# A change to a kernel

A Trainium2 kernel in raw Bass for eight cores. Each change is traced through the code before it is run; then its result is given, and at the end why.

## The inputs

From the reference program:

~~~python
kernel_name = 'mk_prb_d1_jaxref_1024_d5003a'
def setup_inputs(seed: int = 0):
    np.random.seed(seed)
    _w = jnp.asarray
    def _L0_attn_setup():
        import jax, jax.numpy as jnp
        import numpy as np
        N_HEAD = 16
        GAMMA_MIN = 0.9
        GAMMA_MAX = 0.999
        GN_EPS = 1e-05
        def _gammas(n_head):
            lo = float(np.log(1.0 - GAMMA_MAX))
            hi = float(np.log(1.0 - GAMMA_MIN))
            return 1.0 - jnp.exp(jnp.linspace(lo, hi, n_head, dtype=jnp.float32))
        key = jax.random.key(seed)
        ks = jax.random.split(key, 5)
        B, T, C = (2, 2048, 1024)
        scale = 0.02
        return {'x': jax.random.normal(ks[0], (B, T, C), dtype=jnp.float32), 'wq': jax.random.normal(ks[1], (C, C), dtype=jnp.float32) * scale, 'wk': jax.random.normal(ks[2], (C, C), dtype=jnp.float32) * scale, 'wv': jax.random.normal(ks[3], (C, C), dtype=jnp.float32) * scale, 'wo': jax.random.normal(ks[4], (C, C), dtype=jnp.float32) * scale, 'gn_w': jnp.ones((C,), dtype=jnp.float32), 'gn_b': jnp.zeros((C,), dtype=jnp.float32)}
    _L0_attn_in = _L0_attn_setup()
    def _L0_ffn_setup():
        import jax, jax.numpy as jnp
        import numpy as np
        DIM = 1024
        HIDDEN = 3072
        SCALE = 1.0 / 127.0
        def _dequant(w_int, dtype):
            return w_int.astype(dtype) * jnp.asarray(SCALE, dtype)
        key = jax.random.key(seed)
        k_x, k_g, k_u, k_d = jax.random.split(key, 4)
        x = jax.random.normal(k_x, (4, 2048, DIM), dtype=jnp.float32)
        w_gate = jax.random.randint(k_g, (HIDDEN, DIM), -127, 128, dtype=jnp.int32)
        w_up = jax.random.randint(k_u, (HIDDEN, DIM), -127, 128, dtype=jnp.int32)
        w_down = jax.random.randint(k_d, (DIM, HIDDEN), -127, 128, dtype=jnp.int32)
        return {'x': x, 'w_gate': w_gate, 'w_up': w_up, 'w_down': w_down}
    _L0_ffn_in = _L0_ffn_setup()
    _d = {
        "L0_attn_x": _L0_attn_in["x"],
        "L0_attn_wq": _L0_attn_in["wq"],
        "L0_attn_wk": _L0_attn_in["wk"],
        "L0_attn_wv": _L0_attn_in["wv"],
        "L0_attn_wo": _L0_attn_in["wo"],
        "L0_attn_gn_w": _L0_attn_in["gn_w"],
        "L0_attn_gn_b": _L0_attn_in["gn_b"],
        "L0_ffn_w_gate": _L0_ffn_in["w_gate"],
        "L0_ffn_w_up": _L0_ffn_in["w_up"],
        "L0_ffn_w_down": _L0_ffn_in["w_down"],
    }
    _x0 = _d["L0_attn_x"]
    _d["L0_attn_x"] = jax.random.normal(jax.random.fold_in(jax.random.key(seed), 1), (32, 2048, 1024), dtype=_x0.dtype)
    del _x0
    return _d
~~~

## The kernel

This version passes the check below.

~~~python
import numpy as np
import ml_dtypes
from contextlib import ExitStack
import concourse.bass as bass
import concourse.mybir as mybir
from concourse.bass_utils import run_bass_kernel_spmd
F32 = mybir.dt.float32
BF16 = mybir.dt.bfloat16
I32 = mybir.dt.int32
AF = mybir.ActivationFunctionType
ALU = mybir.AluOpType
B, T, C, H, D, FF = 32, 2048, 1024, 16, 64, 3072
NCORES = 8
NSEQ = B // NCORES
CT = 512
NCH = T // CT
NPAIR = H // 2
NFM = FF // 128
R = 14
NA, NGU, ND = 12, NFM, 16
PER_CHUNK = NGU + ND
PER_SEQ = NA + NCH * PER_CHUNK
LN_EPS = 1e-5
GN_EPS = 1e-5
INV127 = 1.0 / 127.0
X0_BEFORE_UNIT = {4: 4, 6: 5, 8: 6, 10: 7}
X0_BEFORE_GU = {0: 8, 1: 9, 2: 10, 3: 11, 8: 12, 9: 13, 10: 14, 11: 15}
def ln_steps(n, k):
    if n == 0:
        return {0: (0,), 1: (1,), 3: (2,), 5: (3,)}.get(k, ())
    return {0: (0, 1), 1: (2, 3)}.get(k, ())
def make_consts():
    lo = float(np.log(1.0 - 0.999))
    hi = float(np.log(1.0 - 0.9))
    lin = np.linspace(lo, hi, H, dtype=np.float32)
    g = 1.0 - np.exp(lin.astype(np.float64))
    i = np.arange(128, dtype=np.float64)
    qdec = np.zeros((128, NPAIR * 128), dtype=np.float32)
    vdec = np.zeros((128, H), dtype=np.float32)
    g128 = np.zeros((128, NPAIR), dtype=np.float32)
    for h in range(H):
        rows = slice(64 * (h % 2), 64 * (h % 2) + 64)
        cols = slice(128 * (h // 2), 128 * (h // 2) + 128)
        qdec[rows, cols] = g[h] ** i
        vdec[:, h] = g[h] ** (-i)
        g128[rows, h // 2] = g[h] ** 128
    mask = np.triu(np.ones((128, 128), dtype=np.float32))
    avg = np.kron(np.eye(2), np.full((64, 64), 1.0 / 64.0)).astype(np.float32)
    ident = np.eye(128, dtype=np.float32).astype(ml_dtypes.bfloat16)
    epsb = np.full((128, 1), LN_EPS, dtype=np.float32)
    return dict(qdec=qdec, vdec=vdec, g128=g128, mask=mask, avg=avg, ident=ident,
                epsb=epsb)
def square_units(wT):
    v = wT.reshape(2, 4, 128, 2, 512)
    return np.ascontiguousarray(v.transpose(3, 0, 2, 1, 4)).reshape(4, 128, 2048)
def paired_units(aT, bT):
    n = aT.shape[1] // 128
    v = np.stack([aT, bT]).reshape(2, 8, 128, n, 128)
    return np.ascontiguousarray(v.transpose(3, 2, 0, 1, 4)).reshape(n, 128, 2048)
def down_units(wT):
    v = wT.reshape(6, 4, 128, 2, 512)
    return np.ascontiguousarray(v.transpose(3, 0, 2, 1, 4)).reshape(12, 128, 2048)
def value_order(n):
    if n == 0:
        return (0, 2, 4, 6, 1, 3, 5, 7)
    return range(0 if n % NCH == 0 else 6, 8)
class Group:
    def __init__(self, index, bank, rank, free):
        self.index, self.bank, self.rank, self.free = index, bank, rank, free
def plan_groups():
    table, down = {}, {}
    evicted = {"a": 0, "v": 0, "o": 0}
    turn = {0: 0, 3: 0}
    freed = {b: None for b in range(8)}
    def put(key, first_bank, by):
        bank = first_bank + turn[first_bank] % 3
        turn[first_bank] += 1
        evicted[by] += 1
        table[key] = Group(len(table), bank, evicted[by], freed[bank])
        freed[bank] = (by, evicted[by])
    for mt in range(4):
        for half in range(2):
            put(("XT", 0, mt, half), 0, "av"[half])
    for s in range(NSEQ):
        for c in range(NCH):
            n = NCH * s + c
            turns_x = s == 0 and c + 1 < NCH
            for i in value_order(n):
                put(("V", n, i), 0, "v")
            for k in range(11):
                if k < 8:
                    put(("Q", n, k), 0, "v")
                elif c + 1 < NCH:
                    put(("V", n + 1, 2 * k - 16), 0, "v")
                else:
                    put(("G", NCH * s, k - 8), 0, "a")
                if s == 0 and 1 <= k <= 8:
                    put(("T", n, k - 1), 0, "a")
                if k < 8:
                    put(("K", n, k), 0, "a")
                elif c + 1 < NCH:
                    put(("V", n + 1, 2 * k - 15), 0, "v")
                else:
                    put(("U", NCH * s, k - 8), 0, "v")
                if turns_x and 2 <= k < 10:
                    put(("XT", n + 1, (k - 2) // 2, k % 2), 0, "a")
        freed[3] = freed[4] = ("s", 16 * NCH * (s + 1))
        freed[5] = ("y", 8 * NCH * (s + 1) - 1)
        freed[6] = ("y", 8 * NCH * (s + 1))
        freed[7] = ("gn", s + 1)
        for c in range(NCH):
            n = NCH * s + c
            mine = 0 if c % 2 == 0 else 3
            for fm in range(3 if c == 0 else 0, NFM):
                put(("G", n, fm), mine, "a")
                put(("U", n, fm), mine, "v")
            for ch in range(2):
                banks = (3, 4, 5, 6) if (c + ch) % 2 == 0 else (7, 0, 1, 2)
                down[(n, ch)] = (banks, [freed[b] for b in banks])
                for b in banks:
                    evicted["o"] += 1
                    freed[b] = ("o", evicted["o"])
    return table, down
def build_nc():
    nc = bass.Bass("TRN2", target_bir_lowering=False)
    dram = {}
    for nm, shp, dt in (("x", [NSEQ, T, C], F32), ("w_a", [NA, 128, 2048], F32),
                        ("w_gu", [NGU, 128, 2048], I32), ("w_dn", [12, 128, 2048], I32),
                        ("w_o", [4, 128, 2048], F32), ("gnw", [128, NPAIR], F32),
                        ("gnb", [128, NPAIR], F32), ("qdec", [128, NPAIR * 128], F32),
                        ("vdec", [128, H], F32), ("g128", [128, NPAIR], F32),
                        ("mask", [128, 128], F32), ("avg", [128, 128], F32),
                        ("ident", [128, 128], BF16), ("epsb", [128, 1], F32)):
        dram[nm] = nc.dram_tensor(nm, shp, dt, kind="ExternalInput").ap()
    dram["out"] = nc.dram_tensor("out", [NSEQ, T, C], F32, kind="ExternalOutput").ap()
    s_w = nc.dram_tensor("s_w", [NA + PER_CHUNK, 128, 2048], BF16, kind="Internal").ap()
    with ExitStack() as ctx:
        def S(name, shape, dt):
            return ctx.enter_context(nc.sbuf_tensor("sb_" + name, shape, dt))
        def sem(name):
            return ctx.enter_context(nc.semaphore(name))
        xnT = S("xnT", [128, NCH * 4096], BF16)
        yT = S("yT", [128, NPAIR * T], BF16)
        h = S("h", [128, NFM * 512], BF16)
        ring = [S(f"ring{i}", [128, 2048], BF16) for i in range(R)]
        xl = [S(f"xl{i}", [128, C], F32) for i in range(2)]
        xr = [S(f"xr{i}", [128, C], F32) for i in range(4)]
        xm = [S(f"xm{i}", [128, C], BF16) for i in range(4)]
        vb_odd = S("vb_odd", [128, 4096], BF16)
        W = S("W", [128, NPAIR * 256], F32)
        Sb = S("Sb", [128, 512], BF16)
        silu2 = S("silu2", [128, 1024], BF16)
        qdec = S("qdec", [128, NPAIR * 128], F32)
        vdec = S("vdec", [128, H], F32)
        g128 = S("g128", [128, NPAIR], F32)
        mask = S("mask", [128, 128], F32)
        avg = S("avg", [128, 128], F32)
        ident = S("ident", [128, 128], BF16)
        epsb = S("epsb", [128, 1], F32)
        gnw = S("gnw", [128, NPAIR], F32)
        gnb = S("gnb", [128, NPAIR], F32)
        lnst = S("lnst", [128, 4 * 20], F32)
        gst = S("gst", [128, NPAIR * 24], F32)
        gmv = S("gmv", [128, NPAIR * 2], F32)
        gsm = S("gsm", [128, 64], F32)
        pb = [ctx.enter_context(nc.psum_tensor(f"pb{i}", [128, 512], F32))
              for i in range(8)]
        x0 = [xl[0], xl[1], xr[0], xr[1], xr[2], xr[3]]
        vb = [h[:, 0:4096], vb_odd[:, 0:4096]]
        qs = [h[:, 4096 + 512 * i:4096 + 512 * (i + 1)] for i in range(4)]
        ks = [h[:, 6144 + 512 * i:6144 + 512 * (i + 1)] for i in range(3)]
        ktm = [h[:, 7680 + 512 * i:7680 + 512 * (i + 1)] for i in range(3)]
        ss = [h[:, 9216 + 1024 * i:9216 + 1024 * (i + 1)] for i in range(3)]
        d_c0, d_c1, d_c2, d_qdec = sem("d_c0"), sem("d_c1"), sem("d_c2"), sem("d_qdec")
        d_qkv, d_fin = sem("d_qkv"), sem("d_fin")
        d_x0 = [sem(f"d_x0_{i}") for i in range(6)]
        d_first = [sem(f"d_first{i}") for i in range(NA)]
        d_ring = [sem(f"d_ring{i}") for i in range(R)]
        d_gu = [sem(f"d_gu{i}") for i in range(6)]
        d_dn = [sem(f"d_dn{i}") for i in range(4)]
        d_xl = [sem(f"d_xl{i}") for i in range(2)]
        d_xr = [sem(f"d_xr{i}") for i in range(4)]
        d_kt = [sem(f"d_kt{i}") for i in range(3)]
        d_xt = [sem(f"d_xt{i}") for i in range(4)]
        d_out = [sem(f"d_out{i}") for i in range(4)]
        p_grp, p_s, p_p, p_y, p_d, p_gn = (sem("p_" + x) for x in
                                           ("grp", "s", "p", "y", "d", "gn"))
        a_ev, a_y, a_sb, a_rt, a_ln, a_gn = (sem("a_" + x) for x in
                                             ("ev", "y", "sb", "rt", "ln", "gn"))
        v_ev, v_s, v_w, v_o, v_zero = (sem("v_" + x) for x in ("ev", "s", "w", "o", "zero"))
        v_st, v_lv, v_lr, v_ln = (sem("v_" + x) for x in ("st", "lv", "lr", "ln"))
        v_gs, v_gc, v_gv, v_gn, v_yn = (sem("v_" + x) for x in ("gs", "gc", "gv", "gn", "yn"))
        table, down = plan_groups()
        by_name = {"a": a_ev, "v": v_ev, "o": v_o, "s": v_s, "y": a_y, "gn": v_gn}
        def unit_a(s, a):
            return PER_SEQ * s + a
        def unit_gu(n, fm):
            return PER_SEQ * (n // NCH) + NA + PER_CHUNK * (n % NCH) + fm
        def unit_d(n, ch, j):
            return unit_gu(n, NGU + 8 * ch + j)
        def turned_by_dma(n, k):
            return (3 if k % 3 < 2 else 2) * (n - NCH) + k // 3 + 1
        def arrived(e, u):
            if u < NA:
                e.wait_ge(d_first[u], 16)
            else:
                e.wait_ge(d_ring[u % R], 16 * (u // R + (1 if u % R >= NA else 0)))
        def half_done(n, ch):
            return 35 * (2 * n + ch)
        def xn_tile(n, kc, a, b):
            o = 4096 * (n % NCH) + 512 * kc
            return xnT[:, o + a:o + b]
        def four(ap):
            return ap.rearrange("p (j t) -> p j t", j=4)
        def each_of_four(ap, w):
            return ap.rearrange("p (j t) -> p j t", j=1).to_broadcast([128, 4, w])
        def sync_program(e):
            for t, nm in ((ident, "ident"), (epsb, "epsb")):
                e.dma_start(out=t[:], in_=dram[nm]).then_inc(d_c0, 16)
            e.wait_ge(d_first[3], 16)
            for t, nm in ((gnw, "gnw"), (gnb, "gnb"), (avg, "avg")):
                e.dma_start(out=t[:], in_=dram[nm]).then_inc(d_c2, 16)
            def released(u):
                s, r = u // PER_SEQ, u % PER_SEQ
                if r < 4:
                    e.wait_ge(p_grp, table[("V", NCH * s + 3, 7)].index + 1)
                elif r < NA:
                    e.wait_ge(p_grp, table[("K", NCH * s + 3, r - 4)].index + 1)
                else:
                    n, f = NCH * s + (r - NA) // PER_CHUNK, (r - NA) % PER_CHUNK
                    if f < NGU:
                        e.wait_ge(p_grp, table[("U", n, f)].index + 1)
                    else:
                        ch, j = (f - NGU) // 8, (f - NGU) % 8
                        e.wait_ge(p_d, half_done(n, ch) + (4 * j + 4 if j < 7 else 35))
            def load(u, src):
                if u >= R:
                    released(u - R)
                e.dma_start(out=ring[u % R][:], in_=s_w[src]).then_inc(d_ring[u % R], 16)
            for s in range(NSEQ):
                if s > 0:
                    if s == 1:
                        e.wait_ge(d_qkv, 16 * NA)
                    for a in range(NA):
                        load(unit_a(s, a), a)
                for c in range(NCH):
                    n = NCH * s + c
                    for f in range(NGU):
                        if n == 0 and f % 4 == 0:
                            e.wait_ge(d_gu[f // 4], 64)
                        load(unit_gu(n, f), NA + f)
                        if f == 18:
                            for mt in range(4):
                                if n > 0:
                                    e.wait_ge(d_out[mt], 16 * n)
                                else:
                                    e.wait_ge(a_ln, 16)
                                e.dma_start(
                                    out=xr[mt][:],
                                    in_=dram["x"][s, CT * c + 128 * mt:
                                                  CT * c + 128 * (mt + 1), :],
                                ).then_inc(d_xr[mt], 16)
                    for f in range(ND):
                        if n == 0 and f % 4 == 0:
                            e.wait_ge(d_dn[f // 4], 64)
                        load(unit_d(n, 0, f), NA + NGU + f)
            n = NSEQ * NCH - 1
            for ch in range(2):
                for mt in range(4):
                    e.wait_ge(v_o, 8 * n + 4 * ch + mt + 1)
                    e.dma_start(
                        out=dram["out"][NSEQ - 1, T - CT + 128 * mt:T - CT + 128 * (mt + 1),
                                        512 * ch:512 * (ch + 1)],
                        in_=xr[mt][:, 512 * ch:512 * (ch + 1)]).then_inc(d_fin, 16)
            e.wait_ge(d_fin, 16 * 8)
        def gpsimd_program(e):
            def load_x0(t):
                if t >= 6:
                    e.wait_ge(a_ln, t - 5)
                e.dma_start(out=x0[t % 6][:], in_=dram["x"][0, 128 * t:128 * (t + 1), :],
                            ).then_inc(d_x0[t % 6], 16)
            load_x0(0)
            load_x0(1)
            for t, nm in ((vdec, "vdec"), (mask, "mask"), (g128, "g128")):
                e.dma_start(out=t[:], in_=dram[nm]).then_inc(d_c1, 16)
            load_x0(2)
            load_x0(3)
            for a in range(NA):
                if a in X0_BEFORE_UNIT:
                    load_x0(X0_BEFORE_UNIT[a])
                if a == 2:
                    e.dma_start(out=qdec[:], in_=dram["qdec"]).then_inc(d_qdec, 16)
                e.dma_start(out=ring[a][:], in_=dram["w_a"][a]).then_inc(d_first[a], 16)
            for f in range(NGU):
                if f in X0_BEFORE_GU:
                    load_x0(X0_BEFORE_GU[f])
                e.dma_start(out=s_w[NA + f], in_=dram["w_gu"][f]).then_inc(d_gu[f // 4], 16)
            for ch in range(2):
                for j in range(8):
                    src = dram["w_dn"][6 * ch + j] if j < 6 else dram["w_o"][2 * ch + j - 6]
                    f = 8 * ch + j
                    e.dma_start(out=s_w[NA + NGU + f], in_=src).then_inc(d_dn[f // 4], 16)
            for n in range(NSEQ * NCH - 1):
                s, c = n // NCH, n % NCH
                if n < 2:
                    for i in range(6):
                        e.wait_ge(p_grp, table[("U", n, 4 * i + 3)].index + 1)
                        e.dma_start(out=s_w[6 * n + i], in_=dram["w_a"][6 * n + i],
                                    ).then_inc(d_qkv, 16)
                for mt in range(4):
                    e.wait_ge(v_o, 8 * n + 5 + mt)
                    e.dma_start(
                        out=dram["out"][s, CT * c + 128 * mt:CT * c + 128 * (mt + 1), :],
                        in_=xr[mt][:]).then_inc(d_out[mt], 16)
            for mt in range(4):
                e.wait_ge(d_out[mt], 16 * (NSEQ * NCH - 1))
        def tensor_program(e):
            def bank_for(key):
                g = table[key]
                if g.free:
                    e.wait_ge(by_name[g.free[0]], g.free[1])
                return pb[g.bank]
            def turn_x(n, mt, half):
                out = bank_for(("XT", n, mt, half))
                e.wait_ge(a_ln, 4 * n + mt + 1)
                for j in range(4):
                    kc = 4 * half + j
                    mm = e.matmul(out[:, 128 * j:128 * (j + 1)],
                                  xm[mt][:, 128 * kc:128 * (kc + 1)], ident[:],
                                  start=True, stop=True)
                mm.then_inc(p_grp, 1)
            def values(n, i):
                s, c, mt, ch = n // NCH, n % NCH, i // 2, i % 2
                out = bank_for(("V", n, i))
                if ch == 0 and n == 0:
                    e.wait_ge(a_ev, table[("XT", 0, mt, 0)].rank)
                    e.wait_ge(v_ev, table[("XT", 0, mt, 1)].rank)
                elif ch == 0 and s == 0:
                    e.wait_ge(a_ev, table[("XT", n, mt, 1)].rank)
                elif ch == 0:
                    e.wait_ge(d_xt[mt], 16 * (n - NCH + 1))
                for kc in range(8):
                    u = unit_a(s, 2 * ch + kc // 4)
                    if c == 0 and mt == 0 and kc % 4 == 0:
                        arrived(e, u)
                    mm = e.matmul(out[:], xn_tile(n, kc, 128 * mt, 128 * (mt + 1)),
                                  ring[u % R][:, 512 * (kc % 4):512 * (kc % 4 + 1)],
                                  start=kc == 0, stop=kc == 7)
                mm.then_inc(p_grp, 1)
            def project(kind, n, k):
                u = unit_a(n // NCH, 4 + k)
                out = bank_for((kind, n, k))
                if kind == "Q" and n % NCH == 0:
                    arrived(e, u)
                o = 0 if kind == "Q" else 1024
                for kc in range(8):
                    mm = e.matmul(out[:], ring[u % R][:, o + 128 * kc:o + 128 * (kc + 1)],
                                  xn_tile(n, kc, 0, 512), start=kc == 0, stop=kc == 7)
                mm.then_inc(p_grp, 1)
            def turn_k(n, k):
                out = bank_for(("T", n, k))
                e.wait_ge(a_ev, table[("K", n, k)].rank)
                for j in range(4):
                    mm = e.matmul(out[:, 128 * j:128 * (j + 1)],
                                  ks[k % 3][:, 128 * j:128 * (j + 1)], ident[:],
                                  start=True, stop=True)
                mm.then_inc(p_grp, 1)
            def inter(n, k):
                gp = 8 * n + k
                if gp >= 2:
                    e.wait_ge(a_y, gp - 1)
                e.wait_ge(a_sb, gp + 1)
                for j in range(4):
                    e.matmul(pb[5 + k % 2][:, 128 * j:128 * (j + 1)],
                             Sb[:, 128 * j:128 * (j + 1)],
                             qs[k % 4][:, 128 * j:128 * (j + 1)],
                             start=j == 0, stop=False, skip_group_check=True)
            def scores(n, k):
                gp = 8 * n + k
                if k == 0 and n % NCH == 0 and n > 0:
                    e.wait_ge(v_o, 8 * n)
                e.wait_ge(a_ev, table[("K", n, k)].rank)
                e.wait_ge(v_ev, table[("Q", n, k)].rank)
                if gp > 0:
                    e.wait_ge(v_s, 2 * gp)
                for j in range(4):
                    for hh in range(2):
                        r = slice(64 * hh, 64 * hh + 64)
                        mm = e.matmul(pb[3 + hh][:, 128 * j:128 * (j + 1)],
                                      ks[k % 3][r, 128 * j:128 * (j + 1)],
                                      qs[k % 4][r, 128 * j:128 * (j + 1)],
                                      start=True, stop=True)
                mm.then_inc(p_s, 1)
            def sums(n, k):
                gp = 8 * n + k
                if k == 0:
                    e.wait_ge(v_ev, table[("V", n, 7)].rank)
                if n < NCH:
                    e.wait_ge(a_ev, table[("T", n, k)].rank)
                else:
                    e.wait_ge(d_kt[k % 3], 16 * turned_by_dma(n, k))
                if gp > 0:
                    e.wait_ge(v_w, 4 * gp)
                for j in range(4):
                    for hh in range(2):
                        mm = e.matmul(pb[7][64 * hh:64 * hh + 64, 64 * j:64 * (j + 1)],
                                      ktm[k % 3][:, 128 * j + 64 * hh:
                                                 128 * j + 64 * hh + 64],
                                      vb[n % 2][:, 1024 * j + 128 * k + 64 * hh:
                                                1024 * j + 128 * k + 64 * hh + 64],
                                      start=True, stop=True)
                mm.then_inc(p_p, 1)
            def intra(n, k):
                gp = 8 * n + k
                e.wait_ge(v_s, 2 * gp + 2)
                for j in range(4):
                    for hh in range(2):
                        mm = e.matmul(pb[5 + k % 2][64 * hh:64 * hh + 64,
                                                    128 * j:128 * (j + 1)],
                                      vb[n % 2][:, 1024 * j + 128 * k + 64 * hh:
                                                1024 * j + 128 * k + 64 * hh + 64],
                                      ss[k % 3][:, 512 * hh + 128 * j:
                                                512 * hh + 128 * (j + 1)],
                                      start=False, stop=True, skip_group_check=True)
                mm.then_inc(p_y, 1)
            def expand(kind, n, fm):
                u = unit_gu(n, fm)
                out = bank_for((kind, n, fm))
                if kind == "G":
                    arrived(e, u)
                o = 0 if kind == "G" else 1024
                for kc in range(8):
                    mm = e.matmul(out[:], ring[u % R][:, o + 128 * kc:o + 128 * (kc + 1)],
                                  xn_tile(n, kc, 0, 512), start=kc == 0, stop=kc == 7)
                mm.then_inc(p_grp, 1)
            def contract(n, ch):
                c = n % NCH
                banks, free = down[(n, ch)]
                for kk in range(32):
                    u = unit_d(n, ch, kk // 4)
                    if kk % 4 == 0:
                        arrived(e, u)
                    if kk < NFM:
                        if ch == 0:
                            e.wait_ge(v_ev, table[("U", n, kk)].rank)
                        rows = h[:, 512 * kk:512 * (kk + 1)]
                    else:
                        if ch == 0:
                            e.wait_ge(v_yn, 8 * n + kk - NFM + 1)
                        o = T * (kk - NFM) + CT * c
                        rows = yT[:, o:o + 512]
                    for mt in range(4):
                        if kk == 0 and free[mt]:
                            e.wait_ge(by_name[free[mt][0]], free[mt][1])
                        mm = e.matmul(pb[banks[mt]][:], rows[:, 128 * mt:128 * (mt + 1)],
                                      ring[u % R][:, 512 * (kk % 4):512 * (kk % 4 + 1)],
                                      start=kk == 0, stop=kk == 31)
                        if kk == 31 or mt == 3:
                            mm.then_inc(p_d, 1)
            def contract_last(n):
                banks, free = down[(n, 1)]
                for mt in range(4):
                    e.wait_ge(by_name[free[mt][0]], free[mt][1])
                    for kk in range(32):
                        u = unit_d(n, 1, kk // 4)
                        if mt == 0 and kk % 4 == 0:
                            arrived(e, u)
                        if kk < NFM:
                            o = 512 * kk + 128 * mt
                            rows = h[:, o:o + 128]
                        else:
                            o = T * (kk - NFM) + CT * (n % NCH) + 128 * mt
                            rows = yT[:, o:o + 128]
                        mm = e.matmul(pb[banks[mt]][:], rows,
                                      ring[u % R][:, 512 * (kk % 4):512 * (kk % 4 + 1)],
                                      start=kk == 0, stop=kk == 31)
                    mm.then_inc(p_d, 1)
            e.wait_ge(d_c0, 16 * 2)
            for mt in range(4):
                turn_x(0, mt, 0)
                turn_x(0, mt, 1)
            e.wait_ge(v_zero, 1)
            for s in range(NSEQ):
                for c in range(NCH):
                    n = NCH * s + c
                    for i in value_order(n):
                        values(n, i)
                    for k in range(11):
                        if k < 8:
                            project("Q", n, k)
                        elif c + 1 < NCH:
                            values(n + 1, 2 * k - 16)
                        else:
                            expand("G", NCH * s, k - 8)
                        if s == 0 and 1 <= k <= 8:
                            turn_k(n, k - 1)
                        if k < 8:
                            project("K", n, k)
                        elif c + 1 < NCH:
                            values(n + 1, 2 * k - 15)
                        else:
                            expand("U", NCH * s, k - 8)
                        if s == 0 and c + 1 < NCH and 2 <= k < 10:
                            turn_x(n + 1, (k - 2) // 2, k % 2)
                        if k >= 3:
                            inter(n, k - 3)
                        if 1 <= k < 9:
                            scores(n, k - 1)
                        if 2 <= k < 10:
                            sums(n, k - 2)
                        if k >= 3:
                            intra(n, k - 3)
                for c in range(NCH):
                    n = NCH * s + c
                    for fm in range(3 if c == 0 else 0, NFM):
                        expand("G", n, fm)
                        expand("U", n, fm)
                        if c == 0 and fm == 6:
                            e.wait_ge(v_gs, s + 1)
                            e.wait_ge(d_c2, 16 * 3)
                            e.matmul(pb[7][:, 0:16], avg[:], gsm[:, 0:16],
                                     start=True, stop=True).then_inc(p_gn, 1)
                    contract(n, 0)
                    if n + 1 < NSEQ * NCH:
                        contract(n, 1)
                    else:
                        contract_last(n)
        def scalar_program(e):
            def load_x(t):
                if t < 16 or t >= 4 * NSEQ * NCH:
                    return
                e.wait_ge(a_ln, t - 1)
                s, row = t // 16, 128 * (t % 16)
                e.dma_start(out=xl[t % 2][:], in_=dram["x"][s, row:row + 128, :]).then_inc(
                    d_xl[t % 2], 16)
            def root(t):
                o = 20 * (t % 4)
                e.wait_ge(v_lv, t + 1)
                e.activation(lnst[:, o + 14:o + 15], lnst[:, o + 13:o + 14], AF.Sqrt,
                             bias=epsb[:, 0:1]).then_inc(a_rt, 1)
            def normalize(t):
                o = 20 * (t % 4)
                e.wait_ge(v_ln, t + 1)
                if t >= 20:
                    e.wait_ge(d_xt[t % 4], 16 * (t // 4 - NCH))
                elif t >= 4:
                    e.wait_ge(p_grp, table[("XT", t // 4 - 1, t % 4, 1)].index + 1)
                src = x0[t % 6] if t < 16 else xl[t % 2]
                e.activation(xm[t % 4][:], src[:], AF.Identity,
                             bias=lnst[:, o + 16:o + 17],
                             scale=lnst[:, o + 15:o + 16]).then_inc(a_ln, 1)
                load_x(t + 2)
            def turn_by_dma(t):
                n, mt = t // 4, t % 4
                e.wait_ge(p_grp, table[("U", n - NCH, NFM - 1)].index + 1)
                e.wait_ge(a_ln, t + 1)
                e.dma_start_transpose(
                    out=xnT[:, 4096 * (n % NCH):4096 * (n % NCH + 1)].rearrange(
                        "p (k t) -> p k t", k=8)[:, :, 128 * mt:128 * (mt + 1)],
                    in_=xm[mt][:]).then_inc(d_xt[mt], 16)
            def evict_x(n, mt, half):
                g = table[("XT", n, mt, half)]
                e.wait_ge(p_grp, g.index + 1)
                e.activation(
                    xnT[:, 4096 * (n % NCH):4096 * (n % NCH + 1)].rearrange(
                        "p (k t) -> p k t", k=8)[:, 4 * half:4 * half + 4,
                                                 128 * mt:128 * (mt + 1)],
                    four(pb[g.bank][:]), AF.Copy).then_inc(a_ev, 1)
            def evict_k(n, k):
                g = table[("K", n, k)]
                e.wait_ge(p_grp, g.index + 1)
                e.activation(ks[k % 3], pb[g.bank][:], AF.Copy).then_inc(a_ev, 1)
            def evict_t(n, k):
                g = table[("T", n, k)]
                e.wait_ge(p_grp, g.index + 1)
                e.activation(ktm[k % 3], pb[g.bank][:], AF.Copy).then_inc(a_ev, 1)
            def turn_k_by_dma(n, k):
                e.wait_ge(a_ev, table[("K", n, k)].rank)
                e.dma_start_transpose(out=four(ktm[k % 3]),
                                      in_=ks[k % 3]).then_inc(d_kt[k % 3], 16)
            def state(n, k):
                gp = 8 * n + k
                e.wait_ge(v_w, 4 * gp + 3)
                if gp > 0:
                    e.wait_ge(p_y, gp)
                for hh in range(2):
                    r = slice(64 * hh, 64 * hh + 64)
                    i = e.activation(four(Sb[r, :])[:, :, 64 * hh:64 * hh + 64],
                                     four(W[r, 256 * k:256 * (k + 1)]), AF.Copy,
                                     scale=g128[r, k:k + 1])
                i.then_inc(a_sb, 1)
            def evict_y(n, k):
                gp = 8 * n + k
                o = T * k + CT * (n % NCH)
                e.wait_ge(p_y, gp + 1)
                e.activation(yT[:, o:o + 512], pb[5 + k % 2][:], AF.Copy).then_inc(a_y, 1)
            def gate(n, fm):
                g = table[("G", n, fm)]
                e.wait_ge(p_grp, g.index + 1)
                if fm >= 2:
                    e.wait_ge(v_ev, table[("U", n, fm - 2)].rank)
                elif n > 0:
                    e.wait_ge(v_ev, table[("U", n - 1, NFM - 2 + fm)].rank)
                e.activation(silu2[:, 512 * (fm % 2):512 * (fm % 2 + 1)], pb[g.bank][:],
                             AF.Silu, scale=INV127).then_inc(a_ev, 1)
            e.wait_ge(d_c0, 16 * 2)
            for t in range(5):
                if t < 4:
                    root(t)
                    normalize(t)
                if t > 0:
                    evict_x(0, t - 1, 0)
            e.wait_ge(v_zero, 1)
            for s in range(NSEQ):
                for c in range(NCH):
                    n = NCH * s + c
                    more_x = s == 0 and c + 1 < NCH
                    for k in range(11):
                        if k >= 4:
                            evict_y(n, k - 4)
                        if n == 0 and k == 3:
                            e.wait_ge(d_c1, 16 * 3)
                        if k >= 3:
                            state(n, k - 3)
                        if k >= 8 and c + 1 == NCH:
                            gate(NCH * s, k - 8)
                        if s == 0 and 1 <= k <= 8:
                            evict_t(n, k - 1)
                        if more_x:
                            for t in ln_steps(n, k - 1):
                                normalize(4 * n + 4 + t)
                        if k < 8:
                            evict_k(n, k)
                            if s > 0:
                                turn_k_by_dma(n, k)
                        if more_x:
                            if 2 <= k < 10:
                                evict_x(n + 1, (k - 2) // 2, k % 2)
                            for t in ln_steps(n, k):
                                root(4 * n + 4 + t)
                    evict_y(n, 7)
                for c in range(NCH):
                    n = NCH * s + c
                    for fm in range(3 if c == 0 else 0, NFM):
                        gate(n, fm)
                        if c == 0 and fm == 9:
                            e.wait_ge(v_gv, s + 1)
                            e.activation(gsm[:, 40:48], gsm[:, 32:40], AF.Sqrt,
                                         bias=epsb[:, 0:1]).then_inc(a_gn, 1)
                    if s + 1 < NSEQ:
                        for t in range(4 * (n + NCH), 4 * (n + NCH) + 4):
                            root(t)
                            normalize(t)
                            turn_by_dma(t)
        def vector_program(e):
            def ln_stats(t):
                o = 20 * (t % 4)
                if t < 16:
                    src = x0[t % 6]
                    e.wait_ge(d_x0[t % 6], 16 * (t // 6 + 1))
                else:
                    src = xl[t % 2]
                    e.wait_ge(d_xl[t % 2], 16 * (t // 2 - 7))
                e.bn_stats(lnst[:, o:o + 6], src[:, 0:512]).then_inc(v_st, 1)
                e.bn_stats(lnst[:, o + 6:o + 12], src[:, 512:1024]).then_inc(v_st, 1)
                e.wait_ge(v_st, 2 * t + 2)
                e.bn_aggr(lnst[:, o + 12:o + 14], lnst[:, o:o + 12]).then_inc(v_lv, 1)
            def ln_scale(t):
                o = 20 * (t % 4)
                e.wait_ge(a_rt, t + 1)
                e.reciprocal(lnst[:, o + 15:o + 16], lnst[:, o + 14:o + 15]).then_inc(v_lr, 1)
                e.wait_ge(v_lr, t + 1)
                e.scalar_tensor_tensor(lnst[:, o + 16:o + 17], lnst[:, o + 12:o + 13], -1.0,
                                       lnst[:, o + 15:o + 16],
                                       ALU.mult, ALU.mult).then_inc(v_ln, 1)
            def evict_q(n, k):
                g = table[("Q", n, k)]
                e.wait_ge(p_grp, g.index + 1)
                e.tensor_mul(four(qs[k % 4]), four(pb[g.bank][:]),
                             each_of_four(qdec[:, 128 * k:128 * (k + 1)], 128),
                             ).then_inc(v_ev, 1)
            def evict_x(mt):
                g = table[("XT", 0, mt, 1)]
                e.wait_ge(p_grp, g.index + 1)
                e.tensor_copy(
                    xnT[:, 0:4096].rearrange("p (k t) -> p k t", k=8)[
                        :, 4:8, 128 * mt:128 * (mt + 1)],
                    four(pb[g.bank][:])).then_inc(v_ev, 1)
            def evict_v(n, i):
                g = table[("V", n, i)]
                mt, ch = i // 2, i % 2
                e.wait_ge(p_grp, g.index + 1)
                o = 1024 * mt + 512 * ch
                e.tensor_mul(
                    vb[n % 2][:, o:o + 512].rearrange("p (h d) -> p h d", h=8),
                    pb[g.bank][:].rearrange("p (h d) -> p h d", h=8),
                    vdec[:, 8 * ch:8 * ch + 8].rearrange("p (h d) -> p h d", d=1).to_broadcast(
                        [128, 8, 64])).then_inc(v_ev, 1)
            def advance(n, k, j):
                gp = 8 * n + k
                o = 256 * k
                if j == 0:
                    e.wait_ge(p_p, gp + 1)
                if j == 3:
                    e.wait_ge(a_sb, gp + 1)
                if j == 3 and n % NCH == NCH - 1:
                    e.memset(W[:, o:o + 64], 0.0).then_inc(v_w, 1)
                    return
                if gp + j > 0:
                    e.wait_ge(v_w, 4 * gp + j)
                to = o + 64 * ((j + 1) % 4)
                e.scalar_tensor_tensor(W[:, to:to + 64], W[:, o + 64 * j:o + 64 * (j + 1)],
                                       g128[:, k:k + 1], pb[7][:, 64 * j:64 * (j + 1)],
                                       ALU.mult, ALU.add).then_inc(v_w, 1)
            def evict_s(n, k):
                gp = 8 * n + k
                e.wait_ge(p_s, gp + 1)
                for hh in range(2):
                    e.tensor_mul(four(ss[k % 3][:, 512 * hh:512 * (hh + 1)]),
                                 four(pb[3 + hh][:]),
                                 each_of_four(mask[:], 128)).then_inc(v_s, 1)
            def y_stats(n, k):
                gp = 8 * n + k
                c = n % NCH
                o = T * k + CT * c
                e.wait_ge(a_y, gp + 1)
                e.bn_stats(gst[:, 24 * k + 6 * c:24 * k + 6 * (c + 1)],
                           yT[:, o:o + 512]).then_inc(v_gc, 1)
            def evict_h(n, fm):
                g = table[("U", n, fm)]
                e.wait_ge(p_grp, g.index + 1)
                e.wait_ge(a_ev, table[("G", n, fm)].rank)
                e.scalar_tensor_tensor(
                    h[:, 512 * fm:512 * (fm + 1)], pb[g.bank][:], INV127 * INV127,
                    silu2[:, 512 * (fm % 2):512 * (fm % 2 + 1)],
                    ALU.mult, ALU.mult).then_inc(v_ev, 1)
            def gn_moments(s):
                e.wait_ge(v_gc, 47 * s + 32)
                for k in range(NPAIR):
                    e.bn_aggr(gmv[:, 2 * k:2 * k + 2],
                              gst[:, 24 * k:24 * (k + 1)]).then_inc(v_gc, 1)
                mv = gmv[:].rearrange("p (k two) -> p k two", two=2)
                col = gsm[:].rearrange("p (a k one) -> p a k one", k=8, one=1)
                base = 47 * s + 32 + 8
                e.wait_ge(v_gc, base)
                e.tensor_mul(col[:, 1], mv[:, :, 0:1], mv[:, :, 0:1]).then_inc(v_gc, 1)
                e.wait_ge(v_gc, base + 1)
                e.tensor_add(col[:, 1], col[:, 1], mv[:, :, 1:2]).then_inc(v_gc, 1)
                e.wait_ge(v_gc, base + 2)
                e.tensor_copy(col[:, 0], mv[:, :, 0:1]).then_inc(v_gs, 1)
            def gn_variance(s):
                base = 47 * s + 32 + 10
                e.wait_ge(p_gn, s + 1)
                e.tensor_copy(gsm[:, 16:32], pb[7][:, 0:16]).then_inc(v_gc, 1)
                e.wait_ge(v_gc, base + 1)
                e.tensor_mul(gsm[:, 32:40], gsm[:, 16:24], gsm[:, 16:24]).then_inc(v_gc, 1)
                e.wait_ge(v_gc, base + 2)
                e.tensor_sub(gsm[:, 32:40], gsm[:, 24:32], gsm[:, 32:40]).then_inc(v_gv, 1)
            def gn_affine(s):
                base = 47 * s + 32 + 12
                e.wait_ge(d_c2, 16 * 3)
                e.wait_ge(a_gn, s + 1)
                e.reciprocal(gsm[:, 40:48], gsm[:, 40:48]).then_inc(v_gc, 1)
                e.wait_ge(v_gc, base + 1)
                e.tensor_mul(gsm[:, 48:56], gsm[:, 40:48], gnw[:]).then_inc(v_gc, 1)
                e.wait_ge(v_gc, base + 2)
                e.scalar_tensor_tensor(gsm[:, 56:64], gsm[:, 16:24], -1.0, gsm[:, 48:56],
                                       ALU.mult, ALU.mult).then_inc(v_gc, 1)
                e.wait_ge(v_gc, base + 3)
                e.tensor_add(gsm[:, 56:64], gsm[:, 56:64], gnb[:]).then_inc(v_gn, 1)
            def y_norm(n, k):
                o = T * k + CT * (n % NCH)
                e.wait_ge(v_gn, n // NCH + 1)
                e.tensor_scalar(yT[:, o:o + 512], yT[:, o:o + 512],
                                gsm[:, 48 + k:49 + k], gsm[:, 56 + k:57 + k],
                                ALU.mult, ALU.add).then_inc(v_yn, 1)
            def add_x(n, ch):
                banks, _ = down[(n, ch)]
                for mt in range(4):
                    if ch == 0:
                        e.wait_ge(d_xr[mt], 16 * (n + 1))
                    last = n == NSEQ * NCH - 1 and ch == 1
                    e.wait_ge(p_d, half_done(n, ch) + (1 if last else 32) + mt)
                    xs = xr[mt][:, 512 * ch:512 * (ch + 1)]
                    e.tensor_add(xs, pb[banks[mt]][:], xs).then_inc(v_o, 1)
            e.memset(W[:], 0.0)
            e.memset(Sb[:], 0.0).then_inc(v_zero, 1)
            e.wait_ge(v_zero, 1)
            for t in range(5):
                if t < 4:
                    ln_stats(t)
                if t > 0:
                    ln_scale(t - 1)
                if t > 1:
                    evict_x(t - 2)
            evict_x(3)
            e.wait_ge(d_c1, 16 * 3)
            for s in range(NSEQ):
                for c in range(NCH):
                    n = NCH * s + c
                    more_x = s == 0 and c + 1 < NCH
                    for i in value_order(n):
                        evict_v(n, i)
                    if n == 0:
                        e.wait_ge(d_qdec, 16)
                    for k in range(11):
                        if k >= 3:
                            for j in range(3):
                                advance(n, k - 3, j)
                        if 2 <= k < 10:
                            evict_s(n, k - 2)
                        if more_x:
                            for t in ln_steps(n, k - 1):
                                ln_scale(4 * n + 4 + t)
                        if k < 8:
                            evict_q(n, k)
                        elif c + 1 < NCH:
                            evict_v(n + 1, 2 * k - 16)
                            evict_v(n + 1, 2 * k - 15)
                        else:
                            evict_h(NCH * s, k - 8)
                        if k >= 3:
                            advance(n, k - 3, 3)
                        if k >= 4:
                            y_stats(n, k - 4)
                        if more_x:
                            for t in ln_steps(n, k):
                                ln_stats(4 * n + 4 + t)
                    y_stats(n, 7)
                gn_moments(s)
                for c in range(NCH):
                    n = NCH * s + c
                    for fm in range(3 if c == 0 else 0, NFM):
                        evict_h(n, fm)
                        if c == 0 and fm == 7:
                            gn_variance(s)
                        if c == 0 and fm == 10:
                            gn_affine(s)
                        if 12 <= fm < 20:
                            y_norm(n, fm - 12)
                    if s + 1 < NSEQ:
                        t = 4 * (n + NCH)
                        ln_stats(t)
                        ln_stats(t + 1)
                        ln_scale(t)
                        ln_stats(t + 2)
                        ln_scale(t + 1)
                        ln_stats(t + 3)
                        ln_scale(t + 2)
                        ln_scale(t + 3)
                    add_x(n, 0)
                    add_x(n, 1)
        with nc.Block() as block:
            @block.sync
            def _(e):
                sync_program(e)
            @block.gpsimd
            def _(e):
                gpsimd_program(e)
            @block.scalar
            def _(e):
                scalar_program(e)
            @block.vector
            def _(e):
                vector_program(e)
            @block.tensor
            def _(e):
                tensor_program(e)
    return nc
def kernel(L0_attn_x, L0_attn_wq, L0_attn_wk, L0_attn_wv, L0_attn_wo,
           L0_attn_gn_w, L0_attn_gn_b, L0_ffn_w_gate, L0_ffn_w_up,
           L0_ffn_w_down):
    x = np.ascontiguousarray(np.asarray(L0_attn_x))
    wqT = np.asarray(L0_attn_wq).T
    wkT = np.asarray(L0_attn_wk).T
    w_a = np.concatenate([square_units(np.asarray(L0_attn_wv).T), paired_units(wqT, wkT)])
    shared = dict(
        w_a=w_a,
        w_gu=paired_units(np.asarray(L0_ffn_w_gate).T, np.asarray(L0_ffn_w_up).T),
        w_dn=down_units(np.asarray(L0_ffn_w_down).T),
        w_o=square_units(np.asarray(L0_attn_wo).T),
        gnw=np.ascontiguousarray(np.asarray(L0_attn_gn_w).reshape(NPAIR, 128).T),
        gnb=np.ascontiguousarray(np.asarray(L0_attn_gn_b).reshape(NPAIR, 128).T))
    shared.update(make_consts())
    nc = build_nc()
    in_maps = []
    for core in range(NCORES):
        m = dict(x=np.ascontiguousarray(x[NSEQ * core:NSEQ * (core + 1)]))
        m.update(shared)
        in_maps.append(m)
    res = run_bass_kernel_spmd(nc, in_maps, core_ids=list(range(NCORES)))
    return np.concatenate([r["out"] for r in res.results], axis=0)
~~~

## The check

Each version is built for the chip and then run in the instruction-level simulator with its race detector on. The run must end, and the outputs must be finite and agree with the reference within bounds. A version can fail by a data race, a semaphore race, a deadlock, NaN or inf, wrong values, a read of memory that it has not written, or a refusal by the build. The simulator fills memory that was never written with NaN and refuses most reads of bytes that still belong to an earlier tile.

## Change 1, to the kernel above

~~~diff
--- before.py
+++ after.py
@@ -28,7 +28,7 @@
 def ln_steps(n, k):
     if n == 0:
         return {0: (0,), 1: (1,), 3: (2,), 5: (3,)}.get(k, ())
-    return {0: (0, 1), 1: (2, 3)}.get(k, ())
+    return {0: (0,), 1: (1,), 2: (2,), 3: (3,)}.get(k, ())
 def make_consts():
     lo = float(np.log(1.0 - 0.999))
     hi = float(np.log(1.0 - 0.9))
@@ -294,12 +294,14 @@
             for f in range(NGU):
                 if f in X0_BEFORE_GU:
                     load_x0(X0_BEFORE_GU[f])
-                e.dma_start(out=s_w[NA + f], in_=dram["w_gu"][f]).then_inc(d_gu[f // 4], 16)
+                e.dma_start(out=s_w[NA + f], in_=dram["w_gu"][f],
+                            max_dma_last_dim=4096).then_inc(d_gu[f // 4], 16)
             for ch in range(2):
                 for j in range(8):
                     src = dram["w_dn"][6 * ch + j] if j < 6 else dram["w_o"][2 * ch + j - 6]
                     f = 8 * ch + j
-                    e.dma_start(out=s_w[NA + NGU + f], in_=src).then_inc(d_dn[f // 4], 16)
+                    e.dma_start(out=s_w[NA + NGU + f], in_=src,
+                                max_dma_last_dim=4096).then_inc(d_dn[f // 4], 16)
             for n in range(NSEQ * NCH - 1):
                 s, c = n // NCH, n % NCH
                 if n < 2:
@@ -399,11 +401,13 @@
                     e.wait_ge(a_ev, table[("T", n, k)].rank)
                 else:
                     e.wait_ge(d_kt[k % 3], 16 * turned_by_dma(n, k))
-                if gp > 0:
-                    e.wait_ge(v_w, 4 * gp)
+                if gp > 1:
+                    e.wait_ge(v_w, 4 * gp - 4)
+                o = 256 * (k % 2)
                 for j in range(4):
                     for hh in range(2):
-                        mm = e.matmul(pb[7][64 * hh:64 * hh + 64, 64 * j:64 * (j + 1)],
+                        mm = e.matmul(pb[7][64 * hh:64 * hh + 64,
+                                            o + 64 * j:o + 64 * (j + 1)],
                                       ktm[k % 3][:, 128 * j + 64 * hh:
                                                  128 * j + 64 * hh + 64],
                                       vb[n % 2][:, 1024 * j + 128 * k + 64 * hh:
@@ -710,7 +714,9 @@
                     e.wait_ge(v_w, 4 * gp + j)
                 to = o + 64 * ((j + 1) % 4)
                 e.scalar_tensor_tensor(W[:, to:to + 64], W[:, o + 64 * j:o + 64 * (j + 1)],
-                                       g128[:, k:k + 1], pb[7][:, 64 * j:64 * (j + 1)],
+                                       g128[:, k:k + 1],
+                                       pb[7][:, 256 * (k % 2) + 64 * j:
+                                             256 * (k % 2) + 64 * (j + 1)],
                                        ALU.mult, ALU.add).then_inc(v_w, 1)
             def evict_s(n, k):
                 gp = 8 * n + k
@@ -816,13 +822,14 @@
                             evict_q(n, k)
                         elif c + 1 < NCH:
                             evict_v(n + 1, 2 * k - 16)
-                            evict_v(n + 1, 2 * k - 15)
-                        else:
-                            evict_h(NCH * s, k - 8)
                         if k >= 3:
                             advance(n, k - 3, 3)
                         if k >= 4:
                             y_stats(n, k - 4)
+                        if k >= 8 and c + 1 < NCH:
+                            evict_v(n + 1, 2 * k - 15)
+                        elif k >= 8:
+                            evict_h(NCH * s, k - 8)
                         if more_x:
                             for t in ln_steps(n, k):
                                 ln_stats(4 * n + 4 + t)
~~~

### Trace

1. The hunks in order.
 - `ln_steps`: for n > 0, one LN tile per trip k = 0..3 instead of two at k = 0 and 1. Touches `lnst`, `xm`, `x0`, `v_lv`, `a_rt`, `v_ln`, `a_ln`.
 - gpsimd: `max_dma_last_dim=4096` on the casting copies into `s_w` (`d_gu`, `d_dn`).
 - `sums`: the wait drops from `v_w >= 4*gp` to `4*gp - 4`, and the output goes to half `256*(k%2)` of `pb[7]`.
 - `advance`: reads the same half of `pb[7]`.
 - vector trip: the odd `evict_v`, or `evict_h`, moves behind `advance(n, k-3, 3)` and `y_stats(n, k-4)`.

2. LN schedule. In chunk n = 1, tiles 8..11 take `ln_stats` at the end of vector trips 0..3, `root` at the end of scalar trips 0..3, and `ln_scale` and `normalize` in trips 1..4. Does `turn_x` meet a tile too late? `turn_x(n+1, mt, half)` runs at k = 2+2*mt and 3+2*mt, so mt 0 at k = 2 needs `a_ln >= 9`, given by `normalize(8)` in trip 1. Then mt 1 at k = 4 needs tile 9 (trip 2), and mt 3 at k = 8 needs tile 11 (trip 4). Each is earlier on the scalar engine than the matching `evict_x`.

3. Cycles through LN. `root(11)` in scalar trip 3 needs `ln_stats(11)` at the end of vector trip 3, behind `advance(n,0,3)`, which needs `a_sb` from `state(n,0)`, earlier in scalar trip 3. `ln_scale(11)` in vector trip 4 needs that root. `load_x0(15)` waits `a_ln >= 10`, reached in chunk 1, while its tile is first used in chunk 2. `load_x(16)` waits `a_ln >= 15` and refills `xl[0]`, last used by tile 12. The slots `lnst` and `xm` are still taken by t % 4 in tile order, with `normalize` waiting on the previous chunk's `XT` group. Counts agree.

4. The DMA argument. Source and destination are both [128, 2048], int32 or fp32 into bf16, issued from gpsimd, where the Trainium skill's DMA page places casts. The shape, bytes and increments (16 per copy, 64 per group of four) do not change. How the builder splits the last dimension under this argument is not printed; the printed lines show no fault from it.

5. Moved evictions. Ranks in `plan_groups` count "v" evictions in the order even V, odd V, or U. The vector engine still issues them in that order. Can the delay close a cycle at k = 8? `advance(n,5,3)` needs `a_sb` from `state(n,5)`, which needs `advance(n,5,0..2)`, already issued, and `p_y` from `intra(n,4)` in tensor trip 7. `y_stats(n,4)` needs `evict_y(n,4)`, from the same `intra`. Neither needs the delayed eviction. With c = 3, `gate(fm=2)` at k = 10 needs `evict_h(0)` from vector trip 8, and the G/U banks wait for evictions at least one trip back in three-bank rotation. No cycle.

6. Bytes of `pb[7]`. gp = 0 writes columns 0..255, gp = 1 columns 256..511, gp = 2 columns 0..255 again. For gp = 2, `v_w >= 4` means all four advances of gp = 0 are done, so the half is free. For gp = 10 the wait is 36, all advances through gp = 8. NPAIR is 8, even, so parity continues across chunks. Each matmul has `start=True, stop=True`, so cleared written-bits lose no accumulation. At n = 4, k = 0, `scores` earlier in the tensor program waits `v_o >= 32`, which frees bank 7 from the down projection. The GroupNorm matmul waits `v_gs`, which follows every advance. By bytes the double buffer holds.

7. The bank. Both halves are one 2 KiB bank: 512 fp32 columns. The Trainium skill's PSUM page states that a TensorE write and a VectorE read in the same bank and quadrant collide even on disjoint columns, and that guarding must be by bank, not address. Question: can `sums(gp)` run while `advance(gp-1, j)` reads bank 7? The removed wait `4*gp` was exactly the one that covered all four of those advances.

8. Substitute orders for j = 0..2. Tensor trip k issues `inter(k-3)`, `scores(k-1)`, `sums(k-2)`, `intra(k-3)`. With n = 0, k = 3, `inter(0,0)` waits `a_sb >= 1`; `state(0,0)` waits `v_w >= 3`. So `advance(0,0,0..2)` end before `inter(0,0)` starts, and `sums(0,1)` comes later. Those three reads are ordered.

9. The fourth read. `advance(0,0,3)` reads `pb[7][:, 192:256]` and brings `v_w` to 4. Vector trip 3, up to that read, is: advances 0..2, `evict_s(0,1)`, `evict_q(0,3)`, `advance(0,0,3)`. Tensor trip 3 reaches `sums(0,1)` after these waits:
 - `a_sb >= 1`;
 - in `scores(0,2)`, K and Q ranks for pair 2 (vector trip 2) and `v_s >= 4`, that is `evict_s(0,1)`;
 - in `sums`, `a_ev` for T(0,1), and no `v_w` wait since gp = 1.
 The latest vector instruction implied is `evict_s(0,1)`, two places before `advance(0,0,3)`. Nothing in the reverse direction holds: `advance(0,0,3)` waits `p_p` only through gp 0 (`p_p >= 1` at j = 0), `a_sb >= 1` and `v_w >= 3`, none of which involves `sums(0,1)`.

10. Does timing keep them apart? Both are released by nearly the same event. After `evict_s(0,1)`, the PE has eight 128-column matmuls of `scores` and then eight of `sums`; the VectorE has one 512-element PSUM multiply and then the 64-column advance. These are similar spans, and the pair recurs for most gp. A middle trip, gp = 20: `sums` waits `v_w >= 76`, while `advance(gp 19, 3)` is what brings 80. In the last chunk of a sequence (c = 3) j = 3 is a memset of W, so there the pair is absent. At a chunk border `sums(n+1,0)` follows `scores(n+1,0)`, which waits for Q of the new chunk, evicted after the old advances, so that pair is ordered. Partitions are 0..127 on both sides, so every quadrant is shared.

11. Weighing. LN, DMA, eviction order and half-bank bytes hold. What remains is an unordered TensorE write and VectorE read in bank 7, first between `sums(0,1)` and `advance(0,0,3)`, recurring in chunks with c < 3. Values would stay right by address, so the failure expected is a reported PSUM bank conflict; the remaining doubt is whether the checker tracks banks or only bytes.

Verdict before the run: it fails with a data race (chance of passing: 27 in 100).

### Result

The version failed with a data race.

~~~text
PsumBankConflict: PSUM bank conflict (core 0): PE WRITE(pb7) and the earlier DVE READ(pb7) both use PSUM bank 7, partitions 0-31, and nothing orders them: the earlier instruction is DVE instruction #56 and engine PE is only synchronized with DVE instructions through #55.
Prior Instruction I-4951 : DVE TensorScalarPtr out=[dt.float32@sb_W_set:[[2048, 128], [1, 64]]] in=[dt.float32@sb_W_set+192:[[2048, 128], [1, 64]], dt.float32@sb_g128_set:[[8, 128], [1, 1]], dt.float32@pb7_set+192:[[512, 128], [1, 64]]] op0=AluOpType.mult reverse0=False op1=AluOpType.add reverse1=False apply_transpose=False is_tensor_scalar_addr=False is_scalar_tensor_tensor=True is_tensor_tensor_scan=False negate_second_output=False  update:S[v_w]++1
Current Instruction I-9969 :  PE Matmult out=[dt.float32@pb7_set+256:[[512, 64], [1, 64]]] in=[dt.bfloat16@sb_h_set+128:[[12288, 128], [1, 64]], dt.bfloat16@sb_h_set+8192:[[12288, 128], [1, 64]]] start_tensor_calc=True stop_tensor_calc=True tile_size=(128, 64) tile_position=(0, 0) 
  F
~~~

## Why change 1 failed

Another version passed the same check. Against the failing version (the hunks that bear on the fault; 6 others are left out):

~~~diff
--- before.py
+++ after.py
@@ -401,13 +403,11 @@
                     e.wait_ge(a_ev, table[("T", n, k)].rank)
                 else:
                     e.wait_ge(d_kt[k % 3], 16 * turned_by_dma(n, k))
-                if gp > 1:
-                    e.wait_ge(v_w, 4 * gp - 4)
-                o = 256 * (k % 2)
+                if gp > 0:
+                    e.wait_ge(v_w, 4 * gp)
                 for j in range(4):
                     for hh in range(2):
-                        mm = e.matmul(pb[7][64 * hh:64 * hh + 64,
-                                            o + 64 * j:o + 64 * (j + 1)],
+                        mm = e.matmul(pb[7][64 * hh:64 * hh + 64, 64 * j:64 * (j + 1)],
                                       ktm[k % 3][:, 128 * j + 64 * hh:
                                                  128 * j + 64 * hh + 64],
                                       vb[n % 2][:, 1024 * j + 128 * k + 64 * hh:
@@ -702,21 +703,19 @@
                         [128, 8, 64])).then_inc(v_ev, 1)
             def advance(n, k, j):
                 gp = 8 * n + k
-                o = 256 * k
+                at = j if n % 2 == 0 else 4 - j
+                to = at + 1 if n % 2 == 0 else at - 1
+                src = W[:, 320 * k + 64 * at:320 * k + 64 * (at + 1)]
+                dst = W[:, 320 * k + 64 * to:320 * k + 64 * (to + 1)]
                 if j == 0:
                     e.wait_ge(p_p, gp + 1)
-                if j == 3:
-                    e.wait_ge(a_sb, gp + 1)
                 if j == 3 and n % NCH == NCH - 1:
-                    e.memset(W[:, o:o + 64], 0.0).then_inc(v_w, 1)
+                    e.memset(dst, 0.0).then_inc(v_w, 1)
                     return
                 if gp + j > 0:
                     e.wait_ge(v_w, 4 * gp + j)
-                to = o + 64 * ((j + 1) % 4)
-                e.scalar_tensor_tensor(W[:, to:to + 64], W[:, o + 64 * j:o + 64 * (j + 1)],
-                                       g128[:, k:k + 1],
-                                       pb[7][:, 256 * (k % 2) + 64 * j:
-                                             256 * (k % 2) + 64 * (j + 1)],
+                e.scalar_tensor_tensor(dst, src, g128[:, k:k + 1],
+                                       pb[7][:, 64 * j:64 * (j + 1)],
                                        ALU.mult, ALU.add).then_inc(v_w, 1)
             def evict_s(n, k):
                 gp = 8 * n + k
~~~

The cause is the new wait in `sums`: `if gp > 1: e.wait_ge(v_w, 4 * gp - 4)`. It assumes that two column halves of `pb[7]` are independent.

The written operands identify the PE side. `sb_h_set+8192` is `ktm[1]` (7680 + 512), `sb_h_set+128` is `vb[0]` at `128 * k` with k = 1, and the output starts at column 256. Counting vector instructions from the two memsets puts `advance(0, 0, 3)`, which reads `pb7_set+192`, at #56 and `evict_q(0, 3)` at #55. The pair is therefore `sums(0, 1)` against `advance(0, 0, 3)`.

For gp = 1 the new code has no `v_w` wait. The original waited for `v_w >= 4`, the increment of that very read.

In the repair, the first printed hunk restores `e.wait_ge(v_w, 4 * gp)` and returns the write to the first 256 columns, and the second returns the read there. The wait is a real cure, since it orders every earlier `advance` read of the bank before the next `sums` write.

The deciding rule is from the Trainium skill's PSUM page and the message agrees: access is guarded by bank and quadrant, and disjoint columns of one bank still collide. A chip that overlapped the two would raise the collision error and could return wrong data. Whether they overlap in time is not run.

The trace in hindsight. Steps 7 and 9 decided it, naming the exact pair reported.

Step 9 is false in "The latest vector instruction implied is `evict_s(0,1)`, two places before". Tensor trip 3 also runs `turn_x(1, 0, 1)`. Its bank is the one Q(0,3) used, because Q, T, K and XT rotate over three banks, so it waits for `evict_q(0, 3)`. That is #55, directly before the read, as the message says.

Step 10's "After `evict_s(0,1)`" start, with a 512-element multiply still ahead of the advance, is therefore false for this pair: only the 64-column advance remains. For s > 0, without `turn_x`, that start can hold.

The doubt in step 11, banks or bytes, is settled: banks. Step 4 rested on an argument whose handling is not printed; the message does not concern it, and the printed hunks of the repair do not touch it.

To carry over. When a PSUM buffer is split into column halves to loosen a wait, check whether both halves lie in one bank; if they do, the other engine's last read must still be ordered before the next TensorE write.
